# A change to a kernel

A Trainium2 kernel in raw Bass. Each change is traced through the code before it is run; then its result is given, and at the end why.

## The inputs

From the reference program:

~~~python
kernel_name = 'mk_decoder_postln_d1_seqx_r8_eb86b8'
~~~

The reference program's inputs, by name, type and shape:

~~~text
x: float32 [8, 128, 512]
ctx_4096: float32 [8, 128, 512]
mask_1x1xSxS2_ff0: float32 [1, 1, 128, 128]
L0_attn_w_in: float32 [1284, 512]
L0_attn_conv_w: float32 [768, 4]
L0_attn_conv_b: float32 [768]
L0_attn_A_log: float32 [4]
L0_attn_D: float32 [4]
L0_attn_dt_bias: float32 [4]
L0_attn_w_out: float32 [512, 512]
L0_attn_ln1_w: float32 [512]
L0_attn_ln2_w: float32 [512]
L0_attn_gate_w: float32 [1792, 512]
L0_attn_up_w: float32 [1792, 512]
L0_attn_down_w: float32 [512, 1792]
L0_xattn_Wq: float32 [4096, 512]
L0_xattn_Wk: float32 [1024, 512]
L0_xattn_Wv: float32 [1024, 512]
L0_xattn_Wo: float32 [512, 4096]
L0_xattn_q_norm_w: float32 [128]
L0_xattn_k_norm_w: float32 [128]
L0_ffn_router_w: float32 [4, 512]
L0_ffn_A: float32 [4, 16, 512]
L0_ffn_B: float32 [4, 512, 16]
~~~

## The kernel

This version passes the check below. Parts that the changes do not touch are left out, as marked.

~~~python
from contextlib import ExitStack
import concourse.bass as bass
from concourse import mybir
B, L, DM = 8, 128, 512
P = 128
KT = DM // P
HALF = 4
NTOK = HALF * L
NH, DSTATE, DCONV = 4, 128, 4
NCONV = 6
NPIECE = NCONV + NH
INTER = 1792
MLP_IT = INTER // (2 * P)
GROUPS, GH, HD = 8, 4, 128
NE, RANK = 4, 16
# ... lines 16 to 18 left out
def build_program(nc, x, ctx_t, mask, consts, fold_in, chan, rows, w_dt, w_in, w_out, w_gu, w_dn,
# ... lines 20 to 25 left out
    X = mybir.AxisListType.X
    ctx = ExitStack()
    with ctx:
        def sb(where, name, shape, dt=fp32):
            return where.enter_context(nc.sbuf_tensor(name, shape, dt))
        def sem(name):
            return ctx.enter_context(nc.semaphore(name))
        def f32(ap):
            return ap.bitcast(fp32)
        act_hi = sb(ctx, "act_hi", [P, KT, B * L], f32r)
        act_lo = sb(ctx, "act_lo", [P, KT, B * L], f32r)
        res = sb(ctx, "res", [P, B, DM])
# ... lines 38 to 42 left out
        ident, tri_half, strict = cst[:, 0:P], cst[:, P:2 * P], cst[:, 2 * P:3 * P]
# ... lines 44 to 50 left out
        rstd = sb(ctx, "rstd", [P, 48])
        bst = sb(ctx, "bst", [P, 2, 6])
        mv = sb(ctx, "mv", [P, 48, 2])
        with ExitStack() as m:
# ... lines 55 to 61 left out
            dt_sb = sb(m, "dt_sb", [P, B * NH])
# ... lines 63 to 69 left out
            zt = sb(m, "zt", [P, NH, B * L])
# ... lines 71 to 77 left out
        ctx_hi = sb(ctx, "ctx_hi", [P, KT, B * L], f32r)
        ctx_lo = sb(ctx, "ctx_lo", [P, KT, B * L], f32r)
        with ExitStack() as m:
            h_hi = sb(m, "h_hi", [P, 2, B * L], f32r)
            h_lo = sb(m, "h_lo", [P, 2, B * L], f32r)
            sg = sb(m, "sg", [P, 2, NTOK])
            hb = sb(m, "hb", [P, 2, NTOK])
            xre = sb(m, "xre", [P, B, DM])
        with ExitStack() as m:
# ... lines 87 to 103 left out
            ra_sb = sb(m, "ra_sb", [P, KT, NE + NE * RANK])
            bl_sb = sb(m, "bl_sb", [NE * RANK, DM])
            cmp_m = sb(m, "cmp_m", [P, 2, NE, NE])
            lg = sb(m, "lg", [P, B, NE])
            c1 = sb(m, "c1", [P, B, NE, NE])
            c2 = sb(m, "c2", [P, B, NE, NE])
            rank_t = sb(m, "rank_t", [P, B, NE])
            lmax = sb(m, "lmax", [P, B])
            ge = sb(m, "ge", [P, B, NE])
            gsum = sb(m, "gsum", [P, B])
            midt = sb(m, "midt", [NE * RANK, B, P])
            mr = sb(m, "mr", [P, B])
# ... lines 116 to 120 left out
            x2t = sb(m, "x2t", [P, 2, KT, P])
            mid = sb(m, "mid", [P, B, NE, RANK])
        bank = [ctx.enter_context(nc.psum_tensor(f"bank{i}", [P, 512], fp32)) for i in range(8)]
        ld_x = [sem(f"ld_x{b}") for b in range(B)]
# ... lines 125 to 136 left out
        n_ssq, n_var, n_rstd, n_x = sem("n_ssq"), sem("n_var"), sem("n_rstd"), sem("n_x")
        n_t, n_hi, n_lo, n_bn, n_mv = sem("n_t"), sem("n_hi"), sem("n_lo"), sem("n_bn"), sem("n_mv")
# ... lines 139 to 161 left out
        vch = sem("vch")
# ... lines 163 to 165 left out
        qtr_done, qp_done, qs_mm = sem("qtr_done"), sem("qp_done"), sem("qs_mm")
        qv_done, qr_done = sem("qv_done"), sem("qr_done")
        kv_mm, ksq_done, vhi_done, kraw_done = sem("kv_mm"), sem("ksq_done"), sem("vhi_done"), sem("kraw_done")
        kvar_done, kr_done, kn_done = sem("kvar_done"), sem("kr_done"), sem("kn_done")
        kt_mm, kt_ev = sem("kt_mm"), sem("kt_ev")
        s_mm, s_done, max_done, p_exp, p_rec, p_norm = (sem("s_mm"), sem("s_done"), sem("max_done"),
                                                        sem("p_exp"), sem("p_rec"), sem("p_norm"))
        pt_mm, pthi_done, ptlo_done = sem("pt_mm"), sem("pthi_done"), sem("ptlo_done")
        pv_mm, othi_done, otlo_done = sem("pv_mm"), sem("othi_done"), sem("otlo_done")
# ... lines 175 to 181 stand in the diff
        WKV_COL = 0
        WQ_COL = [1024, 1536, 3072, 3584]
        OUT_BANK = [6, 6, 6, 6, 6, 7, 6, 7]
# ... lines 185 to 190 stand in the diff
            return raw_b[:, (p - 4) * 512:(p - 3) * 512] if 4 <= p < 8 else raw_a[:, p % 8 * 512:(p % 8 + 1) * 512]
        @block.sync
        def _(sp_eng):
            def load_x(b):
                sp_eng.dma_start(res[:, b, :], x[b]).then_inc(ld_x[b], 16)
            def load_win(p):
                if p >= 8:
                    sp_eng.wait_ge(win_l, p - 7)
                sp_eng.dma_start(mamba_raw(p), w_in[p]).then_inc(ld_win[p % 8], 16)
# ... lines 200 to 244 left out
            sp_eng.wait_ge(n_x, 16)
# ... lines 246 to 262 left out
            sp_eng.wait_ge(n_x, 24)
            sp_eng.dma_start(mask_sb[:, :], mask).then_inc(ld_small[4], 16)
            sp_eng.dma_start(ra_sb[:, :, :], w_ra).then_inc(ld_lora[0], 16)
            sp_eng.dma_start(bl_sb[:, :], w_b).then_inc(ld_lora[1], 16)
# ... lines 267 to 276 left out
            with sp_eng.Fori(0, GROUPS - 1) as g:
                next_group(g)
            for b in range(B):
                sp_eng.wait_ge(n_x, 33 + b)
                sp_eng.dma_start(out[b], res[:, b, :]).then_inc(st_out, 16)
            sp_eng.wait_ge(st_out, 16 * B)
        @block.tensor
        def _(pe):
            mm = nc.tensor.matmul
            def mm3(o, l_hi, l_lo, r_hi, r_lo, first, last):
                mm(o, l_hi, r_hi, start=first, stop=False)
                mm(o, l_hi, r_lo, start=False, stop=False)
                return mm(o, l_lo, r_hi, start=False, stop=last)
            def norm_t(i, banks):
                pe.wait_ge(n_x, i + 1)
                if i >= 2:
                    pe.wait_ge(n_lo, i - 1)
                for k in range(KT):
                    t = nc.tensor.transpose(banks[i % 2][:, k * P:(k + 1) * P],
                                            xn[:, i % 2, k * P:(k + 1) * P], ident)
                t.then_inc(n_t, 1)
            order = [(n, p) for n in range(2) for p in range(NPIECE)]
            def in_step(f):
                n, p = order[f]
                pe.wait_ge(win_l, p + 1)
                pe.wait_ge(n_lo, 4 * n + 4)
# ... lines 303 to 308 left out
                for k in range(KT):
                    c0 = p * 512 + k * P
                    tok = slice(n * NTOK, (n + 1) * NTOK)
# ... lines 312 to 314 left out
            def dt_step(n):
                pe.wait_ge(dt_w, 2)
                pe.wait_ge(n_lo, 4 * n + 4)
# ... lines 318 to 324 left out
            def dt_turn(n):
                pe.wait_ge(dt_ev, n + 1)
                for j in range(HALF):
                    t = nc.tensor.transpose(bank[6][:, j * NH:(j + 1) * NH], dt_row[:, j * L:(j + 1) * L],
                                            ident[0:NH, 0:NH])
                t.then_inc(dt_t, 1)
            def ssm1(b):
                n, tok = b // HALF, slice(b % HALF * L, (b % HALF + 1) * L)
# ... lines 333 to 335 left out
                nc.tensor.transpose(bank[7][:, 0:P], xbc[:, n, 0, tok], ident).then_inc(xt_mm, 1)
# ... lines 337 to 339 left out
                mm(bank[2][:, :], strict, md[:, b % 2, :, :], start=True, stop=True).then_inc(cum_mm, 1)
                if b >= 2:
                    pe.wait_ge(att_done, b - 1)
                mm(bank[3 + b % 2][:, :], xbc[:, n, 1, tok], xbc[:, n, 2:6, tok], start=True, stop=True).then_inc(sc_mm, 1)
            def ssm2(b):
# ... lines 345 to 348 left out
                mm(bank[5][:, :], xtok[:, b % 2, :], att[:, :, :], start=True, stop=True).then_inc(y_mm, 1)
            def out_step(b):
# ... lines 351 to 354 left out
                elif b:
# ... lines 356 to 428 left out
            def dn_step(c, b):
# ... lines 430 to 434 left out
                elif b >= 2:
                    pe.wait_ge(o_add, 8 + 8 * c + b - 1)
                tok = slice(b * L, (b + 1) * L)
# ... lines 438 to 442 left out
            def kv_step(g, n, j):
# ... lines 444 to 450 left out
                tok = slice((4 * n + j) * L, (4 * n + j + 1) * L)
# ... lines 452 to 456 left out
            def mlp_step(c):
                first, last = (isinstance(c, int) and c == x for x in (0, MLP_IT - 1))
                if first:
                    pe.wait_ge(n_lo, 12)
# ... lines 461 to 465 left out
                if first:
                    pe.wait_ge(n_lo, 16)
                gu_step(c, 0, 1)
                gu_step(c, 1, 1)
                for b in range(B):
                    dn_step(c, b)
                    if last and b >= 3:
# ... lines 473 to 481 left out
            def q_step(g, n, h):
# ... lines 483 to 485 left out
                tok = slice(n * NTOK, (n + 1) * NTOK)
# ... lines 487 to 501 left out
            def qs_step(g, n):
# ... lines 503 to 506 left out
                mm(bank[7][:, 0:GH * 16], fold[:, :], qpart[:, n, :], start=True, stop=True).then_inc(qs_mm, 1)
            def kt_step(g, n):
                pe.wait_ge(kn_done, 2 * g + n + 1)
                wait_bank(g, 5 * n + 4)
                for j in range(HALF):
                    t = nc.tensor.transpose(bank[(5 * n + 4) % 2][:, j * P:(j + 1) * P], kraw[:, j, :], ident)
                t.then_inc(kt_mm, 1)
            def s_step(g, jj):
# ... lines 515 to 518 left out
                if not (isinstance(g, int) and t_i == 0):
                    pe.wait_ge(s_done, t_i)
                tok = slice(j * L, (j + 1) * L)
                for h in range(GH):
                    t = mm(bank[3][:, h * L:(h + 1) * L], q_t[:, n, h, tok], k_t[:, n, tok],
                           start=True, stop=True)
                t.then_inc(s_mm, 1)
            def pt_step(g, jj):
                t_i = 8 * g + jj
                pe.wait_ge(p_norm, t_i + 1)
                if not (isinstance(g, int) and t_i == 0):
                    pe.wait_ge(ptlo_done, t_i)
                for h in range(GH):
                    t = nc.tensor.transpose(bank[4][:, h * L:(h + 1) * L], pb[:, jj % 2, h, :], ident)
                t.then_inc(pt_mm, 1)
            def pv_step(g, jj):
                t_i = 8 * g + jj
                pe.wait_ge(ptlo_done, t_i + 1)
                if not (isinstance(g, int) and t_i == 0):
                    pe.wait_ge(otlo_done, t_i)
# ... lines 539 to 541 left out
            def d_step(g, jj):
                t_i = 8 * g + jj
                pe.wait_ge(otlo_done, t_i + 1)
                if not (isinstance(g, int) and t_i == 0):
                    pe.wait_ge(d_add, t_i)
                for h in range(GH):
                    hs = slice(h * L, (h + 1) * L)
                    c0 = WO_COL[h]
                    if jj == 0:
                        pe.wait_ge(wo_l, 4 * g + h + 1)
                    t = mm3(bank[6][:, :], ot_hi[:, hs], ot_lo[:, hs], w_hi[:, c0:c0 + 512],
                            w_lo[:, c0:c0 + 512], h == 0, h == GH - 1)
                t.then_inc(d_mm, 1)
            def slot(g, jj, lead=True, before=True):
# ... lines 556 to 567 left out
                pt_step(g, jj)
                if before:
                    d_step(*((g, jj - 1) if jj else (g - 1, 7)))
# ... lines 571 to 573 left out
            pe.wait_ge(n_lo, 20)
# ... lines 575 to 579 left out
            pe.wait_ge(n_lo, 24)
            q_step(0, 1, 0)
            pe.wait_ge(o_add, 8 + 8 * MLP_IT)
            pe.wait_ge(ld_small[7], 16)
            qs_step(0, 0)
            s_step(0, 0)
            slot(0, 0, before=False)
            with pe.Fori(0, GROUPS - 1) as g:
                for jj in range(1, 8):
                    slot(g, jj)
                slot(g + 1, 0)
            def lora_in(b):
# ... lines 592 to 600 stand in the diff
                pe.wait_ge(n_x, i + 1)
                if i >= 26:
                    pe.wait_ge(f_x2t, i - 25)
                for k in range(KT):
                    t = nc.tensor.transpose(tb[i % 2][:, k * P:(k + 1) * P], res[:, i - 24, k * P:(k + 1) * P],
                                            ident)
# ... lines 607 to 638 stand in the diff
                slot(last, jj, lead=False)
            pe.wait_ge(kt_ev, 2 * GROUPS)
            pe.wait_ge(q_ev, 8 * GROUPS)
# ... lines 642 to 661 stand in the diff
            A = nc.scalar.activation
            def square(i):
                if i < 8:
                    act.wait_ge(ld_x[i], 16)
                else:
                    act.wait_ge(o_add, i - 7)
                if i >= 1:
                    act.wait_ge(n_ssq, i)
                A(junk[:, :], res[:, i % 8, :], ACT.Square, accum_out=stat[:, i:i + 1]).then_inc(n_ssq, 1)
            def norm_hi(i, banks):
                act.wait_ge(n_t, i + 1)
                b = i % 8
                A(act_hi[:, :, b * L:(b + 1) * L], banks[i % 2][:, :].rearrange("p (k n) -> p k n", k=KT),
                  ACT.Copy).then_inc(n_hi, 1)
            def win_hi(p):
                act.wait_ge(ld_win[p % 8], 16 * (p // 8 + 1))
                A(w_hi[:, p * 512:(p + 1) * 512], mamba_raw(p), ACT.Copy).then_inc(win_h, 1)
# ... lines 679 to 686 left out
            A(wdt_hi[:, :], wdt_raw[:, :], ACT.Copy).then_inc(dt_w, 1)
# ... lines 688 to 690 left out
            A(a2[:, :], row_sb[:, 2 * DM:2 * DM + NH], ACT.Exp).then_inc(setup_a, 1)
# ... lines 692 to 694 left out
            def in_evac(f):
                n, p = order[f]
                act.wait_ge(in_mm, f + 1)
                if p < NCONV:
# ... lines 699 to 703 left out
                    A(pre[:, q % 2, :, DCONV - 1:], bank[f % 2][:, :].rearrange("p (s n) -> p s n", s=HALF),
# ... lines 705 to 707 left out
                    A(cbuf[:, q % 3, :], bank[f % 2][:, :], ACT.Identity,
                      bias=cw[:, NCONV * DCONV + p:NCONV * DCONV + p + 1],
                      scale=cw[:, p * DCONV + DCONV - 1:p * DCONV + DCONV]).then_inc(conv_ev, 1)
                else:
# ... lines 712 to 714 left out
                    A(th[:, 0, :], bank[f % 2][:, :], ACT.Tanh, scale=0.5).then_inc(z_th, 1)
            def conv_tanh(q):
# ... lines 717 to 719 left out
                A(th[:, 1 + q % 2, :], cbuf[:, q % 3, :], ACT.Tanh).then_inc(conv_th, 1)
            def dt_evac(n):
# ... lines 722 to 724 left out
                A(dt_row[:, :], bank[6][0:NH, :], ACT.Copy).then_inc(dt_ev, 1)
            def dt_exp(n):
                act.wait_ge(dt_a, n + 1)
                A(sp[:, 2, :], sp[:, 1, :], ACT.Exp).then_inc(dt_exp_done, 1)
            def x_evac(b):
# ... lines 730 to 732 left out
                A(xtok[:, b % 2, :], bank[7][:, 0:P], ACT.Copy).then_inc(xt_ev, 1)
            def decay(b):
# ... lines 735 to 739 left out
                for h in range(NH):
                    t = A(em[:, b % 2, h, :], bank[2][:, h * L:(h + 1) * L], ACT.Exp, scale=a2[:, h:h + 1])
                t.then_inc(exp_done, 1)
            def y_split(b):
# ... lines 744 to 746 left out
                A(y_hi[:, b % 4, :, :], yb[:, b % 2, :, :], ACT.Copy).then_inc(yhi_done, 1)
# ... lines 748 to 803 left out
            def wout_hi(k):
# ... lines 805 to 807 left out
                A(w_hi[:, OUT_COL + k * 512:OUT_COL + (k + 1) * 512], raw_b[:, k * 512:(k + 1) * 512],
# ... lines 809 to 824 left out
            def gu_hi(c, i):
# ... lines 826 to 830 left out
                A(w_hi[:, GU_COL + i * 512:GU_COL + (i + 1) * 512], raw_a[:, i * 512:(i + 1) * 512],
# ... lines 832 to 858 left out
            def silu(c, m_i):
# ... lines 860 to 862 left out
                A(sg[:, m_i % 2, :], bank[(2, 4)[m_i % 2]][:, :], ACT.Silu).then_inc(silu_done, 1)
            def h_split(c, m_i):
# ... lines 865 to 868 left out
                A(h_hi[:, k, n * NTOK:(n + 1) * NTOK], hb[:, m_i % 2, :], ACT.Copy).then_inc(hhi_done, 1)
            def ctx_split(i):
                act.wait_ge(ld_ctx[i % 2], 16 * (i // 2 + 1))
                if i == 0:
                    act.wait_ge(o_mm, 8)
                    act.wait_ge(n_x, 16)
                A(ctx_hi[:, i // 2, i % 2 * 512:(i % 2 + 1) * 512],
                  raw_b[:, 1024 + i % 2 * 512:1536 + i % 2 * 512], ACT.Copy).then_inc(cx_h, 1)
            def mlp_step(c):
                first, last = (isinstance(c, int) and c == x for x in (0, MLP_IT - 1))
                for m_i in range(4):
# ... lines 880 to 892 left out
                    if last and m_i == 1:
# ... lines 894 to 897 left out
                if not last:
                    for i in range(4):
                        gu_hi(c + 1, i)
            def wkv_hi(g, i):
# ... lines 902 to 906 left out
                A(w_hi[:, WKV_COL + i * 512:WKV_COL + (i + 1) * 512], raw_b[:, i * 512:(i + 1) * 512],
                  ACT.Copy).then_inc(wkv_h, 1)
            def wq_hi(g, h):
# ... lines 910 to 914 left out
                A(w_hi[:, WQ_COL[h]:WQ_COL[h] + 512], raw_a[:, h * 512:(h + 1) * 512],
                  ACT.Copy).then_inc(wq_h, 1)
            def wo_hi(g, h):
# ... lines 918 to 922 left out
                A(w_hi[:, WO_COL[h]:WO_COL[h] + 512], raw_b[:, h * 512:(h + 1) * 512], ACT.Copy)\
# ... lines 924 to 928 left out
            def q_evac(g, n, h):
# ... lines 930 to 933 left out
                A(q2[:, h % 2, :], bank[(5 * n + h) % 2][:, :], ACT.Square).then_inc(qsq_done, 1)
                if not (isinstance(g, int) and 8 * g + 4 * n < 8):
                    act.wait_ge(s_mm, 8 * g + 4 * n - 4)
                A(q_t[:, n, h, :], bank[(5 * n + h) % 2][:, :], ACT.Copy).then_inc(q_ev, 1)
            def kv_evac(g, n, j):
# ... lines 939 to 944 left out
                A(junk[:, 0:HD], kv_bank(g, n, j)[:, 0:HD], ACT.Square, accum_out=kv[:, 0, j:j + 1])\
# ... lines 946 to 948 left out
                A(v_hi[:, n, j, :], kv_bank(g, n, j)[:, HD:2 * HD], ACT.Copy).then_inc(vhi_done, 1)
            def kt_evac(g, n):
# ... lines 951 to 956 left out
                A(k_t[:, n, :], bank[(5 * n + 4) % 2][:, :], ACT.Copy, scale=qk_w[:, 0:1]).then_inc(kt_ev, 1)
            def softmax_exp(g, jj):
                t_i = 8 * g + jj
                act.wait_ge(max_done, t_i + 1)
                for h in range(GH):
                    t = A(pb[:, jj % 2, h, :], pb[:, jj % 2, h, :], ACT.Exp, bias=nmax[:, jj % 2, h:h + 1],
                          accum_out=psum_[:, jj % 2, h:h + 1])
                t.then_inc(p_exp, 1)
            def pt_evac(g, jj):
# ... lines 966 to 968 left out
                A(pt_hi[:, :], bank[4][:, :], ACT.Copy).then_inc(pthi_done, 1)
            def ot_evac(g, jj):
# ... lines 971 to 973 left out
                A(ot_hi[:, :], bank[5][:, :], ACT.Copy).then_inc(othi_done, 1)
# ... lines 975 to 998 left out
            def res_copy(i):
                act.wait_ge(n_x, i + 1)
                A(res[:, i - 16, :], xn[:, i % 2, :], ACT.Copy).then_inc(res_x, 1)
# ... lines 1002 to 1017 left out
            with act.Fori(0, GROUPS - 1) as g:
                for jj in range(1, 8):
                    slot(g, jj)
                slot(g + 1, 0, refill=False)
            def x2_evac(b):
                act.wait_ge(n_t, 25 + b)
                if b >= 2:
                    act.wait_ge(ra_mm, b - 1)
                A(x2t[:, b % 2, :, :], tb[b % 2][:, :].rearrange("p (k n) -> p k n", k=KT), ACT.Copy)\
                    .then_inc(f_x2t, 1)
# ... lines 1028 to 1065 stand in the diff
            TT = nc.gpsimd.tensor_tensor
            def lo(dst, src, hi, done):
                TT(dst, src, f32(hi), ALU.subtract).then_inc(done, 1)
            def rsqrt(i):
                pool.wait_ge(n_var, i + 1)
                TT(rstd[:, i:i + 1], var[:, i:i + 1], pow_m[:, 0:1], ALU.pow).then_inc(n_rstd, 1)
            def win_rest(p):
                pool.wait_ge(win_h, p + 1)
                s = slice(p * 512, (p + 1) * 512)
                lo(w_lo[:, s], mamba_raw(p), w_hi[:, s], win_l)
# ... lines 1076 to 1084 left out
            TT(diag_d[:, :, :], d2[:, :].unsqueeze(2).to_broadcast([P, NH, L]),
               ident.unsqueeze(1).to_broadcast([P, NH, L]), ALU.mult).then_inc(diag_done, 1)
            TT(qk_w[:, :], chan_sb[:, nq:nq + 1], chan_sb[:, nq + 1:nq + 2], ALU.mult).then_inc(setup_p, 1)
            for p in range(2, 6):
                win_rest(p)
            def decay_in(b):
# ... lines 1091 to 1096 left out
                TT(md[:, b % 2, :, :], dt_sb[:, b * NH:(b + 1) * NH].unsqueeze(2).to_broadcast([P, NH, L]),
                   tri_half.unsqueeze(1).to_broadcast([P, NH, L]), ALU.mult).then_inc(md_done, 1)
            def decay_out(b):
                pool.wait_ge(exp_done, b + 1)
                TT(em[:, b % 2, :, :], em[:, b % 2, :, :], md[:, b % 2, :, :], ALU.mult).then_inc(em_done, 1)
# ... lines 1102 to 1109 left out
            def wout_rest(k):
                pool.wait_ge(wout_h, k + 1)
                s = slice(OUT_COL + k * 512, OUT_COL + (k + 1) * 512)
# ... lines 1113 to 1129 left out
            def gu_rest(c, i):
                pool.wait_ge(gu_h, 4 * c + i + 1)
                s = slice(GU_COL + i * 512, GU_COL + (i + 1) * 512)
                lo(w_lo[:, s], raw_a[:, i * 512:(i + 1) * 512], w_hi[:, s], gu_l)
            def dn_rest(c, i):
                pool.wait_ge(dn_h, 2 * c + i + 1)
                s = slice(DN_COL + i * 512, DN_COL + (i + 1) * 512)
# ... lines 1137 to 1156 left out
            def add_x(b):
                pool.wait_ge(ld_xre[b // HALF], 16)
                pool.wait_ge(n_x, 9 + b)
                TT(res[:, b, :], res[:, b, :], xre[:, b, :], ALU.add).then_inc(x_add, 1)
            def mlp_step(c):
                first, last = (isinstance(c, int) and c == x for x in (0, MLP_IT - 1))
                for m_i in range(4):
                    k, n = m_i % 2, m_i // 2
                    pool.wait_ge(hhi_done, 4 * c + m_i + 1)
                    tok = slice(n * NTOK, (n + 1) * NTOK)
# ... lines 1167 to 1173 left out
                    if last and m_i == 1:
# ... lines 1175 to 1178 left out
                if not last:
                    for i in range(4):
                        gu_rest(c + 1, i)
            def wkv_rest(g, i):
                pool.wait_ge(wkv_h, 2 * g + i + 1)
                s = slice(WKV_COL + i * 512, WKV_COL + (i + 1) * 512)
                lo(w_lo[:, s], raw_b[:, i * 512:(i + 1) * 512], w_hi[:, s], wkv_l)
            def wq_rest(g, h):
                pool.wait_ge(wq_h, 4 * g + h + 1)
                s = slice(WQ_COL[h], WQ_COL[h] + 512)
                lo(w_lo[:, s], raw_a[:, h * 512:(h + 1) * 512], w_hi[:, s], wq_l)
            def wo_rest(g, h):
                pool.wait_ge(wo_h, 4 * g + h + 1)
                s = slice(WO_COL[h], WO_COL[h] + 512)
# ... lines 1193 to 1197 left out
            def q_rsqrt(g, n):
                u = 2 * g + n
                pool.wait_ge(qv_done, u + 1)
                if not (isinstance(g, int) and u < 2):
                    pool.wait_ge(s_done, 4 * u - 4)
                TT(qr[:, 4 * n:4 * n + 4, :].rearrange("p h j -> p (h j)"),
                   qv[:, 4 * n:4 * n + 4, :].rearrange("p h j -> p (h j)"), pow_m[:, 0:4 * HALF], ALU.pow)\
                    .then_inc(qr_done, 1)
            def k_rsqrt(g, n):
# ... lines 1207 to 1209 left out
                TT(kv[:, 2, :], kv[:, 1, :], pow_m[:, 0:HALF], ALU.pow).then_inc(kr_done, 1)
            def p_scale(g, jj):
                pool.wait_ge(p_rec, 8 * g + jj + 1)
                TT(pb[:, jj % 2, :, :], pb[:, jj % 2, :, :],
                   prec[:, jj % 2, :].unsqueeze(2).to_broadcast([P, GH, L]), ALU.mult).then_inc(p_norm, 1)
# ... lines 1215 to 1248 left out
            last = GROUPS - 1
# ... lines 1250 to 1259 left out
        def _(dve):
            V = nc.vector
            TT, STT, TS = V.tensor_tensor, V.scalar_tensor_tensor, V.tensor_scalar
            count = [0]
            def link(ins):
                count[0] += 1
                ins.then_inc(vch, 1)
                dve.wait_ge(vch, count[0])
            def lo(dst, src, hi, done):
                TT(dst, src, f32(hi), ALU.subtract).then_inc(done, 1)
            def rms_var(i):
                dve.wait_ge(n_ssq, i + 1)
                TS(var[:, i:i + 1], stat[:, i:i + 1], 1.0 / DM, EPS, ALU.mult, ALU.add).then_inc(n_var, 1)
            def rms_x(i):
# ... lines 1274 to 1278 left out
                STT(xn[:, i % 2, :], res[:, i % 8, :], rstd[:, i:i + 1],
                    row_sb[:, i // 8 * DM:(i // 8 + 1) * DM], ALU.mult, ALU.mult).then_inc(n_x, 1)
# ... lines 1281 to 1286 left out
            V.memset(pre[:, :, :, :], 0.0).then_inc(setup_v, 1)
            V.memset(pow_m[:, :], -0.5).then_inc(setup_v, 1)
# ... lines 1289 to 1300 left out
            TT(wdt_lo[:, :], wdt_raw[:, :], f32(wdt_hi[:, :]), ALU.subtract).then_inc(dt_w, 1)
            dve.wait_ge(ld_small[2], 16)
            dve.wait_ge(ld_small[5], 16)
            TS(cw[:, :], chan_sb[:, 0:NCONV * DCONV + NCONV], 0.5, None, ALU.mult)
            TS(d2[:, :], row_sb[:, 2 * DM + NH:2 * DM + 2 * NH], 0.5, None, ALU.mult).then_inc(setup_v, 1)
            norm_lo(3, nb)
            dve.wait_ge(setup_a, 1)
            TS(a2[:, :], a2[:, :], -2.0, None, ALU.mult)
            V.tensor_copy(sp[:, 6, 0:NH], row_sb[:, 2 * DM + 2 * NH:2 * DM + 3 * NH]).then_inc(setup_v, 1)
            def conv(q, beside=None):
# ... lines 1311 to 1313 left out
                for k in (2, 1, 0):
                    t = STT(c, pre[:, q % 2, :, k:k + L], cw[:, p * DCONV + k:p * DCONV + k + 1], c,
                            ALU.mult, ALU.add)
                    if k == 0:
                        t.then_inc(conv_c, 1)
                    elif k == 1 and beside:
# ... lines 1320 to 1324 left out
                    else:
                        link(t)
            def conv_silu(q):
                dve.wait_ge(conv_th, q + 1)
                STT(xbc[:, q // NCONV, q % NCONV, :], th[:, 1 + q % 2, :], 1.0, cbuf[:, q % 3, :],
                    ALU.add, ALU.mult).then_inc(conv_out, 1)
            def z_silu(i):
# ... lines 1332 to 1334 left out
                STT(zt[:, h, n * NTOK:(n + 1) * NTOK], th[:, 0, :], 1.0, bank[f % 2][:, :], ALU.add, ALU.mult)\
                    .then_inc(z_out, 1)
            def dt_in(n):
                dve.wait_ge(dt_t, n + 1)
                bias = sp[:, 6, 0:NH].unsqueeze(1).to_broadcast([P, HALF, NH])
                link(TT(sp[:, 0, :].rearrange("p (b h) -> p b h", h=NH),
                        bank[6][:, 0:HALF * NH].rearrange("p (b h) -> p b h", h=NH), bias, ALU.add))
                link(TS(sp[:, 1, :], sp[:, 0, :], 0.0, None, ALU.min))
                link(TS(sp[:, 0, :], sp[:, 0, :], 0.0, None, ALU.max))
                link(TT(sp[:, 3, :], sp[:, 1, :], sp[:, 0, :], ALU.subtract))
                V.tensor_copy(sp[:, 1, :], sp[:, 3, :]).then_inc(dt_a, 1)
            def dt_out(n):
                dve.wait_ge(dt_exp_done, n + 1)
                link(TS(sp[:, 3, :], sp[:, 2, :], 2.0, None, ALU.add))
                link(V.reciprocal(sp[:, 4, :], sp[:, 3, :]))
                link(TT(sp[:, 3, :], sp[:, 2, :], sp[:, 4, :], ALU.mult))
                link(TT(sp[:, 4, :], sp[:, 3, :], sp[:, 3, :], ALU.mult))
                link(TS(sp[:, 5, :], sp[:, 4, :], 2.0 / (2 * ATANH_TERMS + 1), None, ALU.mult))
                for k in range(ATANH_TERMS - 1, 0, -1):
                    link(STT(sp[:, 5, :], sp[:, 5, :], 2.0 / (2 * k + 1), sp[:, 4, :], ALU.add, ALU.mult))
                link(STT(sp[:, 5, :], sp[:, 5, :], 2.0, sp[:, 3, :], ALU.add, ALU.mult))
                TT(dt_sb[:, n * HALF * NH:(n + 1) * HALF * NH], sp[:, 5, :], sp[:, 0, :], ALU.add)\
                    .then_inc(dt_done, 1)
            def att_mul(b):
# ... lines 1359 to 1364 left out
                link(TT(att[:, :, :], em[:, b % 2, :, :], bank[3 + b % 2][:, :].rearrange("p (h n) -> p h n", h=NH),
                        ALU.mult))
                TT(att[:, :, :], att[:, :, :], diag_d[:, :, :], ALU.add).then_inc(att_done, 1)
            def y_out(b):
# ... lines 1369 to 1372 left out
                TT(yb[:, b % 2, :, :], zt[:, :, b * L:(b + 1) * L],
                   bank[5][:, :].rearrange("p (h n) -> p h n", h=NH), ALU.mult).then_inc(y1_done, 1)
            def add_res(i, b, o):
                dve.wait_ge(o_mm, i + 1)
                TT(res[:, b, :], res[:, b, :], bank[o][:, :], ALU.add).then_inc(o_add, 1)
# ... lines 1378 to 1456 left out
            add_res(5, 5, OUT_BANK[5])
            rms_var(13)
            norm_lo(10, tb)
            rms_x(12)
            add_res(6, 6, OUT_BANK[6])
            rms_var(14)
            norm_lo(11, tb)
            rms_x(13)
            add_res(7, 7, OUT_BANK[7])
# ... lines 1466 to 1476 stand in the diff
                TS(var[:, i:i + 1], mv[:, i, 1:2], EPS, None, ALU.add).then_inc(n_var, 1)
            def ln_x(i):
                b = i % 8
                dve.wait_ge(n_rstd, i + 1)
                dve.wait_ge(n_t, i - 1)
                TS(xn[:, i % 2, :], res[:, b, :], mv[:, i, 0:1], rstd[:, i:i + 1], ALU.subtract, ALU.mult)\
                    .then_inc(n_x, 1)
            def ctx_rest(i):
                dve.wait_ge(cx_h, i + 1)
                cs = slice(i % 2 * 512, (i % 2 + 1) * 512)
                lo(ctx_lo[:, i // 2, cs], raw_b[:, 1024 + i % 2 * 512:1536 + i % 2 * 512],
                   ctx_hi[:, i // 2, cs], cx_l)
            def v_rest(g, n, j):
# ... lines 1490 to 1494 left out
                V.tensor_copy(kraw[:, j, :], kv_bank(g, n, j)[:, 0:HD]).then_inc(kraw_done, 1)
            def mlp_step(c):
                first, last = (isinstance(c, int) and c == x for x in (0, MLP_IT - 1))
                for m_i in range(4):
# ... lines 1499 to 1502 left out
                    TT(hb[:, m_i % 2, :], sg[:, m_i % 2, :], bank[(3, 5)[m_i % 2]][:, :], ALU.mult)\
# ... lines 1504 to 1513 left out
                for b in range(B):
# ... lines 1515 to 1520 left out
                    if last:
                        dve.wait_ge(o_add, 9 + 8 * c + b)
                        ln_stats(16 + b)
# ... lines 1524 to 1533 left out
            def k_var(g, n):
# ... lines 1535 to 1537 left out
                TS(kv[:, 1, :], kv[:, 0, :], 1.0 / HD, EPS, ALU.mult, ALU.add).then_inc(kvar_done, 1)
            def k_norm(g, n):
                dve.wait_ge(kr_done, 2 * g + n + 1)
                dve.wait_ge(kraw_done, 8 * g + 4 * n + 4)
                TT(kraw[:, :, :], kraw[:, :, :], kv[:, 2, :].unsqueeze(2).to_broadcast([P, HALF, HD]), ALU.mult)\
                    .then_inc(kn_done, 1)
            def q_part(g, n, h):
# ... lines 1545 to 1548 left out
                V.transpose(q2t[:, :], q2[:, h % 2, :]).then_inc(qtr_done, 1)
                dve.wait_ge(qtr_done, i + 1)
                V.tensor_reduce(qpart[:, n, h * 16:(h + 1) * 16], q2t[:, :].rearrange("p (t d) -> p t d", d=32),
                                X, ALU.add).then_inc(qp_done, 1)
            def q_var(g, n):
# ... lines 1554 to 1557 left out
                for tb in range(4):
                    rows_ = slice(32 * tb, 32 * tb + 32)
                    t = TS(qv[rows_, 4 * n:4 * n + 4, :].rearrange("p h j -> p (h j)"),
                           bank[7][rows_, 0:GH * 16].rearrange("p (c t) -> p c t", t=4)[:, :, tb],
                           HD * EPS, None, ALU.add)
                t.then_inc(qv_done, 1)
            def softmax_max(g, jj):
# ... lines 1565 to 1570 left out
                for h in range(GH):
                    t = STT(pb[:, jj % 2, h, :], bank[3][:, h * L:(h + 1) * L], qr[:, 4 * n + h, j:j + 1],
                            mask_sb[:, :], ALU.mult, ALU.add)
                t.then_inc(s_done, 1)
                dve.wait_ge(s_done, t_i + 1)
                V.tensor_reduce(nmax[:, jj % 2, :], pb[:, jj % 2, :, :], X, ALU.max, negate=True)\
                    .then_inc(max_done, 1)
            def softmax_rec(g, jj):
                dve.wait_ge(p_exp, 8 * g + jj + 1)
                V.reciprocal(prec[:, jj % 2, :], psum_[:, jj % 2, :]).then_inc(p_rec, 1)
            def pt_rest(g, jj):
                dve.wait_ge(pthi_done, 8 * g + jj + 1)
                lo(pt_lo[:, :], bank[4][:, :], pt_hi[:, :], ptlo_done)
            def ot_rest(g, jj):
                dve.wait_ge(othi_done, 8 * g + jj + 1)
                lo(ot_lo[:, :], bank[5][:, :], ot_hi[:, :], otlo_done)
            def add_out(g, jj):
                t_i = 8 * g + jj
                dve.wait_ge(d_mm, t_i + 1)
                TT(res[:, jj, :], res[:, jj, :], bank[6][:, :], ALU.add).then_inc(d_add, 1)
            def slot(g, jj, lead=True, before=True):
# ... lines 1592 to 1596 left out
                if j < 3:
# ... lines 1598 to 1601 left out
                    pt_rest(g, jj)
# ... lines 1603 to 1605 left out
                else:
                    pt_rest(g, jj)
# ... lines 1608 to 1610 left out
                if before:
                    add_out(*((g, jj - 1) if jj else (g - 1, 7)))
                softmax_rec(*turn)
                if j == 2:
                    q_var(pg, pn)
                ot_rest(g, jj)
# ... lines 1617 to 1630 left out
            softmax_rec(0, 0)
            slot(0, 0, before=False)
            with dve.Fori(0, GROUPS - 1) as g:
                for jj in range(1, 8):
                    slot(g, jj)
                slot(g + 1, 0)
            def ln2(i):
                b = i % 8
                dve.wait_ge(n_rstd, i + 1)
                TS(res[:, b, :], res[:, b, :], mv[:, i, 0:1], rstd[:, i:i + 1], ALU.subtract, ALU.mult).then_inc(n_x, 1)
            def last_mean(b):
# ... lines 1642 to 1683 stand in the diff
            link(t)
            for e in range(NE):
                if e:
                    t = V.memset(cmp_m[:, 0, e, 0:e], 1.0)
                if e < NE - 1:
                    t = V.memset(cmp_m[:, 1, e, e + 1:NE], 1.0)
            link(t)
# ... lines 1691 to 1713 stand in the diff
                dve.wait_ge(d_add, 8 * last + b + 1)
                ln_stats(24 + b)
                if b:
                    ln2(23 + b)
# ... lines 1718 to 1741 stand in the diff
           L0_attn_D, L0_attn_dt_bias, L0_attn_w_out, L0_attn_ln1_w, L0_attn_ln2_w, L0_attn_gate_w,
           L0_attn_up_w, L0_attn_down_w, L0_xattn_Wq, L0_xattn_Wk, L0_xattn_Wv, L0_xattn_Wo,
           L0_xattn_q_norm_w, L0_xattn_k_norm_w, L0_ffn_router_w, L0_ffn_A, L0_ffn_B):
    import numpy as np
    import concourse.bacc as bacc
    from concourse.bass_utils import run_bass_kernel_spmd
    a = np.asarray
    def pieces(w, cols):
        n = w.shape[0] // cols
# ... lines 1751 to 1756 left out
    w_q = pieces(L0_xattn_Wq, P).reshape(GROUPS, GH, P, 512).transpose(0, 2, 1, 3).reshape(GROUPS, P, 2048)
    wk, wv = (a(w).reshape(GROUPS, HD, KT, P).transpose(0, 3, 2, 1) for w in (L0_xattn_Wk, L0_xattn_Wv))
    w_o = a(L0_xattn_Wo).T.reshape(GROUPS, GH, HD, DM).transpose(0, 2, 1, 3).reshape(GROUPS, P, 2048)
# ... lines 1760 to 1762 left out
    arrays = {
        "x": a(x),
        "ctx_t": a(ctx_4096).reshape(B * L, KT, P).transpose(1, 2, 0),
# ... lines 1766 to 1779 left out
        "w_kv": np.concatenate([wk, wv], 3).reshape(GROUPS, P, 1024),
        "w_o": w_o,
        "w_ra": np.concatenate([a(L0_ffn_router_w), a(L0_ffn_A).reshape(NE * RANK, DM)], 0)
                  .reshape(NE + NE * RANK, KT, P).transpose(2, 1, 0),
        "w_b": a(L0_ffn_B).transpose(0, 2, 1).reshape(NE * RANK, DM),
# ... lines 1785 to 1793 left out
~~~

## The check

Each version is built for the chip and then run in the instruction-level simulator with its race detector on. The run must end, and the outputs must be finite and agree with the reference within bounds. A version can fail by a data race, a semaphore race, a deadlock, NaN or inf, wrong values, a read of memory that it has not written, or a refusal by the build. The simulator fills memory that was never written with NaN and refuses most reads of bytes that still belong to an earlier tile.

## Change 1, to the kernel above

~~~diff
--- before.py
+++ after.py
@@ -175,7 +175,7 @@
         d_mm, d_add = sem("d_mm"), sem("d_add")
         f_x2t, ra_mm, lg_done, f_exp, mid_done = (sem("f_x2t"), sem("ra_mm"), sem("lg_done"),
                                                   sem("f_exp"), sem("mid_done"))
-        mt_mm, mt_ev, dl_mm, dl_add, mr_done = sem("mt_mm"), sem("mt_ev"), sem("dl_mm"), sem("dl_add"), sem("mr_done")
+        mt_mm, mt_ev, dl_mm, mr_done = sem("mt_mm"), sem("mt_ev"), sem("dl_mm"), sem("mr_done")
         block = ctx.enter_context(nc.Block())
         OUT_COL = 0
         DN_COL, GU_COL = 2048, 3072
@@ -185,6 +185,13 @@
         WQ_SLOT = {1: (0, 1), 3: (2,), 4: (3,)}
         WO_COL = [2048, 2560, 4096, 4608]
         RAC = NE + NE * RANK
+        GATES = [(0, 4), (4, 6), (6, 8)]
+        DL_BANK = [4, 5, 6, 7, 0, 1, 4, 5]
+        RA_BANK = [2, 7, 3]
+        def gates_of(b):
+            return 0 if b < 4 else 1 if b < 6 else 2
+        def ra_bank(i):
+            return bank[RA_BANK[i]][:, 0:(GATES[i][1] - GATES[i][0]) * RAC].rearrange("p (b c) -> p b c", c=RAC)
         def kv_bank(g, n, j):
             return bank[2 + j % 2] if isinstance(g, int) and g == n == 0 else bank[2]
         def mamba_raw(p):
@@ -592,9 +599,12 @@
                 if b == 0:
                     pe.wait_ge(ld_lora[0], 16)
                 pe.wait_ge(f_x2t, b + 1)
-                o = bank[(2, 7)[b // 4]]
+                if b == 6:
+                    pe.wait_ge(s_done, 8 * GROUPS)
+                i = gates_of(b)
+                o, c = bank[RA_BANK[i]], b - GATES[i][0]
                 for k in range(KT):
-                    t = mm(o[:, b % 4 * RAC:(b % 4 + 1) * RAC], x2t[:, b % 2, k, :], ra_sb[:, k, :],
+                    t = mm(o[:, c * RAC:(c + 1) * RAC], x2t[:, b % 2, k, :], ra_sb[:, k, :],
                            start=(k == 0), stop=(k == KT - 1))
                 t.then_inc(ra_mm, 1)
             def f_norm_t(i):
@@ -607,32 +617,39 @@
                 t.then_inc(n_t, 1)
             def mt_step(i):
                 pe.wait_ge(mid_done, i + 1)
-                for b in range(4 * i, 4 * i + 4):
-                    t = nc.tensor.transpose(bank[(2, 7)[i]][0:NE * RANK, b % 4 * P:(b % 4 + 1) * P],
+                if i:
+                    pe.wait_ge(mt_ev, i)
+                b0, b1 = GATES[i]
+                for b in range(b0, b1):
+                    t = nc.tensor.transpose(bank[2][0:NE * RANK, (b - b0) * P:(b - b0 + 1) * P],
                                             mid[:, b, :, :].rearrange("p e r -> p (e r)"), ident)
                 t.then_inc(mt_mm, 1)
             def dl_step(b):
+                pe.wait_ge(mt_ev, gates_of(b) + 1)
                 if b == 0:
                     pe.wait_ge(ld_lora[1], 16)
-                    pe.wait_ge(s_done, 8 * GROUPS)
                     pe.wait_ge(ptlo_done, 8 * GROUPS)
-                pe.wait_ge(mt_ev, b // 4 + 1)
-                if b >= 2:
-                    pe.wait_ge(dl_add, b - 1)
-                mm(bank[3 + b % 2][:, :], midt[:, b, :], bl_sb[:, :], start=True, stop=True)\
-                    .then_inc(dl_mm, 1)
+                elif b == 1:
+                    pe.wait_ge(otlo_done, 8 * GROUPS)
+                elif b == 2:
+                    pe.wait_ge(d_add, 8 * GROUPS)
+                elif b == 3:
+                    pe.wait_ge(mid_done, 2)
+                elif b in (4, 5):
+                    pe.wait_ge(f_x2t, 8)
+                    pe.wait_ge(n_lo, 24)
+                elif b >= 6:
+                    pe.wait_ge(n_x, 33 + b - 6)
+                o = bank[DL_BANK[b]]
+                mm(o[:, :], midt[:, b, :], bl_sb[:, :], start=True, stop=False)
+                mm(o[:, :], ident, res[:, b, :], start=False, stop=True).then_inc(dl_mm, 1)
             def last_slot(jj, fill):
-                if jj == 4:
-                    d_step(last, 3)
                 if jj < 7:
                     s_step(last, jj + 1)
-                pt_step(last, jj)
                 for step, b in fill:
                     step(b)
-                if jj > 4:
-                    d_step(last, jj - 1)
-                if jj == 7:
-                    mt_step(0)
+                pt_step(last, jj)
+                d_step(last, jj - 1)
                 pv_step(last, jj)
             last = GROUPS - 1
             for jj in range(1, 4):
@@ -642,20 +659,22 @@
             pe.wait_ge(qv_done, 2 * GROUPS)
             last_slot(4, ((f_norm_t, 24), (f_norm_t, 25)))
             last_slot(5, ((lora_in, 0), (f_norm_t, 26), (lora_in, 1), (f_norm_t, 27)))
-            last_slot(6, ((lora_in, 2), (lora_in, 3), (f_norm_t, 28)))
-            last_slot(7, ((lora_in, 4), (f_norm_t, 29)))
-            dl_step(0)
+            last_slot(6, ((lora_in, 2), (f_norm_t, 28), (lora_in, 3)))
+            last_slot(7, ((f_norm_t, 29), (lora_in, 4)))
             lora_in(5)
             d_step(last, 7)
-            dl_step(1)
+            mt_step(0)
             f_norm_t(30)
+            dl_step(0)
             lora_in(6)
             f_norm_t(31)
+            dl_step(1)
             lora_in(7)
-            dl_step(2)
-            dl_step(3)
             mt_step(1)
-            for b in range(4, 8):
+            for b in range(2, 5):
+                dl_step(b)
+            mt_step(2)
+            for b in range(5, 8):
                 dl_step(b)
         @block.scalar
         def _(act):
@@ -1028,38 +1047,44 @@
             def last_norm(b):
                 act.wait_ge(n_rstd, 33 + b)
                 act.wait_ge(mr_done, b + 1)
-                A(res[:, b, :], res[:, b, :], ACT.Identity, bias=mr[:, b:b + 1], scale=rstd[:, 32 + b:33 + b])\
+                A(res[:, b, :], bank[DL_BANK[b]][:, :], ACT.Identity, bias=mr[:, b:b + 1],
+                  scale=rstd[:, 32 + b:33 + b])\
                     .then_inc(n_x, 1)
             def gate_exp(i):
                 act.wait_ge(lg_done, i + 1)
-                A(ge[:, 4 * i:4 * i + 4, :], ge[:, 4 * i:4 * i + 4, :], ACT.Exp).then_inc(f_exp, 1)
+                tl = slice(*GATES[i])
+                A(ge[:, tl, :], ge[:, tl, :], ACT.Exp).then_inc(f_exp, 1)
             def mt_evac(i):
                 act.wait_ge(mt_mm, i + 1)
-                A(midt[:, 4 * i:4 * i + 4, :], bank[(2, 7)[i]][0:NE * RANK, :].rearrange("p (b n) -> p b n", b=4),
+                b0, b1 = GATES[i]
+                A(midt[:, b0:b1, :], bank[2][0:NE * RANK, 0:(b1 - b0) * P].rearrange("p (b n) -> p b n", n=P),
                   ACT.Copy).then_inc(mt_ev, 1)
             last = GROUPS - 1
             for jj in range(1, 4):
                 slot(last, jj, lead=False, refill=False)
             def last_slot(jj, tiles):
+                for b in tiles:
+                    x2_evac(b)
                 pt_evac(last, jj)
                 if jj < 7:
                     softmax_exp(last, jj + 1)
-                for b in tiles:
-                    x2_evac(b)
-                if jj == 7:
-                    mt_evac(0)
+                else:
+                    gate_exp(0)
                 ot_evac(last, jj)
             last_slot(4, (0, 1))
             last_slot(5, (2, 3))
             last_slot(6, (4,))
-            gate_exp(0)
             last_slot(7, (5,))
+            mt_evac(0)
             x2_evac(6)
+            gate_exp(1)
             x2_evac(7)
-            gate_exp(1)
+            mt_evac(1)
             last_norm(0)
-            mt_evac(1)
-            for b in range(1, B):
+            gate_exp(2)
+            last_norm(1)
+            mt_evac(2)
+            for b in range(2, B):
                 last_norm(b)
         @block.gpsimd
         def _(pool):
@@ -1466,11 +1491,11 @@
             rms_var(15)
             norm_lo(12, tb)
             rms_x(14)
-            def ln_stats(i):
+            def ln_stats(i, src=None):
                 b = i % 8
                 if i >= 18:
                     dve.wait_ge(n_mv, i - 17)
-                V.bn_stats(bst[:, i % 2, :], res[:, b, :]).then_inc(n_bn, 1)
+                V.bn_stats(bst[:, i % 2, :], res[:, b, :] if src is None else src).then_inc(n_bn, 1)
                 dve.wait_ge(n_bn, i - 15)
                 V.bn_aggr(mv[:, i, :], bst[:, i % 2, :]).then_inc(n_mv, 1)
                 dve.wait_ge(n_mv, i - 15)
@@ -1642,42 +1667,44 @@
                 dve.wait_ge(n_rstd, 33 + b)
                 STT(mr[:, b:b + 1], mv[:, 32 + b, 0:1], -1.0, rstd[:, 32 + b:33 + b], ALU.mult, ALU.mult)\
                     .then_inc(mr_done, 1)
+            def gates_max(i):
+                tl = slice(*GATES[i])
+                nt = GATES[i][1] - GATES[i][0]
+                dve.wait_ge(ra_mm, GATES[i][1])
+                link(V.tensor_copy(lg[:, tl, :], ra_bank(i)[:, :, 0:NE]))
+                link(V.tensor_reduce(lmax[:, tl], lg[:, tl, :], X, ALU.max))
+                TT(ge[:, tl, :], lg[:, tl, :], lmax[:, tl].unsqueeze(2).to_broadcast([P, nt, NE]), ALU.subtract)\
+                    .then_inc(lg_done, 1)
             def gates_rank(i):
-                tl = slice(4 * i, 4 * i + 4)
-                ps = bank[(2, 7)[i]][:, 0:4 * RAC].rearrange("p (b c) -> p b c", b=4)
-                dve.wait_ge(ra_mm, 4 * i + 4)
-                link(V.tensor_copy(lg[:, tl, :], ps[:, :, 0:NE]))
-                own = lg[:, tl, :].unsqueeze(3).to_broadcast([P, 4, NE, NE])
-                other = lg[:, tl, :].unsqueeze(2).to_broadcast([P, 4, NE, NE])
+                tl = slice(*GATES[i])
+                nt = GATES[i][1] - GATES[i][0]
+                own = lg[:, tl, :].unsqueeze(3).to_broadcast([P, nt, NE, NE])
+                other = lg[:, tl, :].unsqueeze(2).to_broadcast([P, nt, NE, NE])
                 TT(c1[:, tl, :, :], other, own, ALU.is_ge)
                 link(TT(c2[:, tl, :, :], other, own, ALU.is_gt))
-                TT(c1[:, tl, :, :], c1[:, tl, :, :], cmp_m[:, 0, :, :].unsqueeze(1).to_broadcast([P, 4, NE, NE]),
+                TT(c1[:, tl, :, :], c1[:, tl, :, :], cmp_m[:, 0, :, :].unsqueeze(1).to_broadcast([P, nt, NE, NE]),
                    ALU.mult)
                 link(TT(c2[:, tl, :, :], c2[:, tl, :, :],
-                        cmp_m[:, 1, :, :].unsqueeze(1).to_broadcast([P, 4, NE, NE]), ALU.mult))
+                        cmp_m[:, 1, :, :].unsqueeze(1).to_broadcast([P, nt, NE, NE]), ALU.mult))
                 link(TT(c1[:, tl, :, :].rearrange("p b e f -> p (b e f)"), c1[:, tl, :, :].rearrange("p b e f -> p (b e f)"),
                         c2[:, tl, :, :].rearrange("p b e f -> p (b e f)"), ALU.add))
-                V.tensor_reduce(rank_t[:, tl, :].rearrange("p b e -> p (b e)"),
-                                c1[:, tl, :, :].rearrange("p b e f -> p (b e) f"), X, ALU.add)
-                link(V.tensor_reduce(lmax[:, tl], lg[:, tl, :], X, ALU.max))
-                TT(ge[:, tl, :], lg[:, tl, :], lmax[:, tl].unsqueeze(2).to_broadcast([P, 4, NE]), ALU.subtract)\
-                    .then_inc(lg_done, 1)
+                link(V.tensor_reduce(rank_t[:, tl, :].rearrange("p b e -> p (b e)"),
+                                     c1[:, tl, :, :].rearrange("p b e f -> p (b e) f"), X, ALU.add))
             def gates_mid(i):
-                tl = slice(4 * i, 4 * i + 4)
-                ps = bank[(2, 7)[i]][:, 0:4 * RAC].rearrange("p (b c) -> p b c", b=4)
+                tl = slice(*GATES[i])
+                nt = GATES[i][1] - GATES[i][0]
                 dve.wait_ge(f_exp, i + 1)
                 fl = ge[:, tl, :].rearrange("p b e -> p (b e)")
                 link(STT(fl, rank_t[:, tl, :].rearrange("p b e -> p (b e)"), 1.5, fl, ALU.is_lt, ALU.mult))
                 link(V.tensor_reduce(gsum[:, tl], ge[:, tl, :], X, ALU.add))
                 link(V.reciprocal(gsum[:, tl], gsum[:, tl]))
                 link(TS(gsum[:, tl], gsum[:, tl], LORA_SCALE, None, ALU.mult))
-                link(TT(ge[:, tl, :], ge[:, tl, :], gsum[:, tl].unsqueeze(2).to_broadcast([P, 4, NE]), ALU.mult))
-                TT(mid[:, tl, :, :], ps[:, :, NE:].rearrange("p b (e r) -> p b e r", e=NE),
-                   ge[:, tl, :].unsqueeze(3).to_broadcast([P, 4, NE, RANK]), ALU.mult).then_inc(mid_done, 1)
-            def add_delta(b):
+                link(TT(ge[:, tl, :], ge[:, tl, :], gsum[:, tl].unsqueeze(2).to_broadcast([P, nt, NE]), ALU.mult))
+                TT(mid[:, tl, :, :], ra_bank(i)[:, :, NE:].rearrange("p b (e r) -> p b e r", e=NE),
+                   ge[:, tl, :].unsqueeze(3).to_broadcast([P, nt, NE, RANK]), ALU.mult).then_inc(mid_done, 1)
+            def out_stats(b):
                 dve.wait_ge(dl_mm, b + 1)
-                TT(res[:, b, :], res[:, b, :], bank[3 + b % 2][:, :], ALU.add).then_inc(dl_add, 1)
-                dve.wait_ge(dl_add, b + 1)
+                ln_stats(32 + b, bank[DL_BANK[b]][:, :])
             for e in range(NE):
                 V.memset(cmp_m[:, 0, e, :], 0.0)
                 t = V.memset(cmp_m[:, 1, e, :], 0.0)
@@ -1691,23 +1718,24 @@
             last = GROUPS - 1
             def last_slot(jj):
                 b = jj - 1
-                if jj == 4:
-                    add_out(last, b)
                 if jj < 7:
                     softmax_max(last, jj + 1)
+                    pt_rest(last, jj)
+                    softmax_rec(last, jj + 1)
+                    add_out(last, b)
+                    dve.wait_ge(d_add, 8 * last + b + 1)
+                    ln_stats(24 + b)
+                    ot_rest(last, jj)
                 else:
+                    pt_rest(last, jj)
+                    gates_max(0)
+                    gates_rank(0)
+                    add_out(last, b)
+                    ot_rest(last, jj)
                     gates_mid(0)
-                pt_rest(last, jj)
-                if jj < 7:
-                    softmax_rec(last, jj + 1)
-                if jj > 4:
-                    add_out(last, b)
-                dve.wait_ge(d_add, 8 * last + b + 1)
-                ln_stats(24 + b)
-                ot_rest(last, jj)
+                    dve.wait_ge(d_add, 8 * last + b + 1)
+                    ln_stats(24 + b)
                 ln2(24 + b)
-                if jj == 6:
-                    gates_rank(0)
             for jj in range(1, 4):
                 slot(last, jj, lead=False)
                 b = jj - 1
@@ -1718,24 +1746,22 @@
             ln2(26)
             for jj in range(4, 8):
                 last_slot(jj)
-            add_delta(0)
             add_out(last, 7)
             dve.wait_ge(d_add, 8 * GROUPS)
             ln_stats(31)
-            ln_stats(32)
+            gates_max(1)
             ln2(31)
-            add_delta(1)
-            ln_stats(33)
+            gates_rank(1)
+            gates_mid(1)
+            out_stats(0)
+            gates_max(2)
             last_mean(0)
-            gates_rank(1)
-            add_delta(2)
-            ln_stats(34)
-            last_mean(1)
-            gates_mid(1)
-            for b in range(3, B):
-                add_delta(b)
-                ln_stats(32 + b)
-                last_mean(b - 1)
+            gates_rank(2)
+            gates_mid(2)
+            for b in range(1, B):
+                out_stats(b)
+                if b > 1:
+                    last_mean(b - 1)
             last_mean(7)
 _OUT = ((B, L, DM), "float32")
 def kernel(x, ctx_4096, mask_1x1xSxS2_ff0, L0_attn_w_in, L0_attn_conv_w, L0_attn_conv_b, L0_attn_A_log,
~~~

### Trace

1. Hunks in order.
   - The semaphore `dl_add` goes. `GATES`, `DL_BANK`, `RA_BANK`, `gates_of` and `ra_bank` arrive.
   - `lora_in` now writes bank 2 (b 0-3), bank 7 (4-5) and bank 3 (6-7), with an `s_done` wait at b = 6.
   - `mt_step` writes only bank 2, in three batches. `dl_step` gets a bank per tile, new waits and a second matmul `ident` x `res[b]`. PE `last_slot` puts the fill before `pt_step`, and `d_step` after it.
   - The PE tail is reordered.
   - ACT: `last_norm` reads PSUM, gate pieces are resized, and `last_slot` and the tail are reordered.
   - DVE: `ln_stats` takes a source, `gates_rank` splits into `gates_max` and `gates_rank`, `add_delta` becomes `out_stats`, and the order changes.

2. Does any use of `dl_add` survive? Its printed uses were in `dl_step` and `add_delta`, and both are rewritten. The left-out lines cannot be inspected for it.

3. Slot 4 on PE: `s_step(5)`, `f_norm_t(24)` and `(25)` (n_x 25, 26), `pt_step(4)`, `d_step(3)`, `pv_step(4)`. DVE has run `ln2(24)`, `(25)` and `(26)` before its slot 4. ACT does `x2_evac(0)` and `(1)` on n_t 25 and 26, then `pt_evac(4)`. DVE does max(5), `pt_rest(4)`, rec(5), `add_out(3)`. The last needs `d_step(3)`, which needs otlo_done 60, given in slot 3, and d_add 59, from `add_out(2)`. It closes.

4. Slot 5: `lora_in(0)` needs f_x2t 1. `f_norm_t(26)` needs n_x 27 and f_x2t 1. `f_norm_t(27)` needs n_x 28, from `ln2(27)`, the end of DVE slot 4. ACT `x2_evac(3)` needs n_t 28 and ra_mm 2, both issued before `pt_step(5)`. Slot 6: `f_norm_t(28)` needs n_x 29 from `ln2(28)`, and `x2_evac(4)` needs ra_mm 3 from `lora_in(2)`. No cycle appears.

5. Slot 7: `f_norm_t(29)` needs n_x 30, from the end of DVE slot 6. `x2_evac(5)` needs ra_mm 4. DVE runs `pt_rest(7)`, then `gates_max(0)` on ra_mm 4. ACT `gate_exp(0)` follows `pt_evac(7)` and needs lg_done 1. Could `ot_evac(7)` behind it block DVE? `ot_rest(7)` comes after `gates_max(0)`, so the exp is already released; `gates_mid(0)` then finds f_exp 1. `add_out(6)` needs `d_step(6)`, which PE issues before `pv_step(7)`.

6. Tail, first half. PE: `lora_in(5)` (f_x2t 6), `d_step(7)` (otlo 64), `mt_step(0)` (mid_done 1), `f_norm_t(30)` (n_x 31), `dl_step(0)` (mt_ev 1), `lora_in(6)` (f_x2t 7), `f_norm_t(31)` (n_x 32, f_x2t 6). ACT: `mt_evac(0)`, `x2_evac(6)` (n_t 31, ra_mm 5), `gate_exp(1)` (lg_done 2). DVE reaches `gates_max(1)` with ra_mm 6 from `lora_in(5)`, then `ln2(31)`. All producers precede their consumers.

7. Tail, second half. `lora_in(7)` needs f_x2t 8, which needs ra_mm 6 and n_t 32. `mt_step(1)` needs mid_done 2; DVE gives it before `out_stats(0)`. `gates_max(2)` needs ra_mm 8. `gates_mid(2)` needs f_exp 3. ACT reaches `gate_exp(2)` after `mt_evac(1)` (mt_mm 2) and `last_norm(0)` (mr_done 1, given before `gates_rank(2)`). ACT then waits in `last_norm(1)` for mr_done 2: DVE's loop at b = 2 needs dl_mm 3, and `dl_step(2)` needs only d_add 64 and mt_ev 1. `dl_step(6)` needs mt_ev 3 from `mt_evac(2)`, which follows `last_norm(1)`, and n_x 33. `dl_step(7)` needs n_x 34. The loop gives `last_mean(1)` to `(6)`, then `(7)`. No deadlock on the printed lines.

8. Does the Pool queue, unseen in its last part, still suit? The DVE order of `softmax_rec(jj+1)`, then `ln_stats(24+b)`, and the rising order of `ln_stats` 30, 31, 32 are kept. The exact Pool order is left out.

9. Bank 2: `mt_step(0)` overwrites logits whose last reader is `gates_mid(0)`; mid_done 1 covers it. `mt_step(1)` waits mt_ev 1 and `mt_step(2)` waits mt_ev 2. Bank 3: `lora_in(6)` waits s_done 64, after the last softmax read. Both its tiles finish before `gates_max(2)`, and start=True of tile 7, issued after tile 6's last matmul, clears only the bits beside finished data.

10. Delta banks.
    - Bank 4 waits ptlo_done 64; `pt_rest` follows pthi, so both readers are done.
    - Bank 5 waits otlo_done 64, and bank 6 waits d_add 64.
    - Bank 7 at b = 3 waits mid_done 2, the last read by `gates_mid(1)`; `q_var` was covered by qv_done 16 before slot 4.
    - Banks 0 and 1 wait f_x2t 8. The definition of `tb` is left out; no printed live use of 2-7 in these slots leaves it another place.
    - Bank 4 again at b = 6: n_x 33 is `last_norm(0)`, and n_x 34 frees bank 5. ACT reads a delta bank only after mr_done, so after the stats read; the two readers do not meet in one bank.

11. The accumulation: start=True over 128 columns of `midt` with K = 64, then start=False with `ident` K = 128, same 128 partitions and 512 columns, back to back. The Trainium skill (PSUM page) says the second adds where bits are set, and the first set them. All operands are fp32 SBUF. The sum is res + delta, the old value.

12. Who owns `res[b]` at that read? `ln2(24+b)` wrote it, and PE passed n_x 25+b in `f_norm_t`. Tile 7 comes after `f_norm_t(31)`. The overwrite in `last_norm(b)` follows dl_mm through the stats, n_rstd and mr_done.

13. n_x has two incrementers, DVE and ACT. Could `last_norm(0)` meet PE's wait for 32? It needs mr_done 1, which DVE posts after `ln2(31)` and after several linked waits. The Trainium skill calls the VectorE queue strict FIFO, and the linked waits stand between. The counts stay 32, then 33.

14. DVE read-after-write: `gates_max` links the copy and the reduce. `gates_rank` now links `rank_t`, which `gates_mid` reads. `c1` before `c2` is covered by the link on `c2`. `ge` goes DVE, lg_done, ACT, f_exp, DVE. Slices of 4, 2 and 2 cover all eight tiles, and the broadcasts use `nt`.

15. Legality: `bn_stats` reads 512 fp32 from one bank, ACT reads PSUM and writes SBUF, and `gates_mid` has one PSUM input. `mt_evac` reads 64 partitions of 2 or 4 blocks of 128, matching `midt[:, b0:b1, :]`.

16. Nothing found fails. The riskiest new access is `dl_step(6)` and `(7)` reusing banks 4 and 5, closed by `pe.wait_ge(n_x, 33 + b - 6)`; next is the tail's cross-engine order, traced without a cycle. The remaining doubt is in left-out Pool and `tb` lines. The forecast is a pass.

Verdict before the run: it passes the check (chance of passing: 87 in 100).

### Result

The version passed the check. It also gave the right result on a Trainium2 chip.

## Why change 1 passed

A near version failed with a data race:

~~~text
PsumBankConflict: PSUM bank conflict (core 0): DVE READ(bank7) and the earlier PE WRITE(bank7) both use PSUM bank 7, partitions 0-31, and nothing orders them: the earlier instruction is PE instruction #4654 and engine DVE is only synchronized with PE instructions through #4640.
Prior Instruction I-2600 :  PE Matmult out=[dt.float32@bank7_set+136:[[512, 128], [1, 68]]] in=[dt.float32@ra_sb_set+204:[[272, 128], [1, 68]], dt.float32@x2t_set+384:[[1024, 128], [1, 128]]] start_tensor_calc=False stop_tensor_calc=True tile_size=(128, 128) tile_position=(0, 0)  update:S[ra_mm]++1
[cut]
~~~

From that version to this one:

~~~diff
--- before.py
+++ after.py
@@ -187,10 +187,10 @@
         RAC = NE + NE * RANK
         GATES = [(0, 4), (4, 6), (6, 8)]
-        DL_BANK = [3, 4, 5, 6, 0, 1, 3, 4]
+        DL_BANK = [4, 5, 6, 7, 0, 1, 4, 5]
+        RA_BANK = [2, 7, 3]
         def gates_of(b):
             return 0 if b < 4 else 1 if b < 6 else 2
         def ra_bank(i):
-            b0, b1 = GATES[i]
-            return bank[(2, 7)[b0 // 4]][:, b0 % 4 * RAC:((b1 - 1) % 4 + 1) * RAC].rearrange("p (b c) -> p b c", c=RAC)
+            return bank[RA_BANK[i]][:, 0:(GATES[i][1] - GATES[i][0]) * RAC].rearrange("p (b c) -> p b c", c=RAC)
         def kv_bank(g, n, j):
             return bank[2 + j % 2] if isinstance(g, int) and g == n == 0 else bank[2]
@@ -600,7 +600,10 @@
                     pe.wait_ge(ld_lora[0], 16)
                 pe.wait_ge(f_x2t, b + 1)
-                o = bank[(2, 7)[b // 4]]
+                if b == 6:
+                    pe.wait_ge(s_done, 8 * GROUPS)
+                i = gates_of(b)
+                o, c = bank[RA_BANK[i]], b - GATES[i][0]
                 for k in range(KT):
-                    t = mm(o[:, b % 4 * RAC:(b % 4 + 1) * RAC], x2t[:, b % 2, k, :], ra_sb[:, k, :],
+                    t = mm(o[:, c * RAC:(c + 1) * RAC], x2t[:, b % 2, k, :], ra_sb[:, k, :],
                            start=(k == 0), stop=(k == KT - 1))
                 t.then_inc(ra_mm, 1)
@@ -626,10 +629,11 @@
                 if b == 0:
                     pe.wait_ge(ld_lora[1], 16)
-                    pe.wait_ge(s_done, 8 * GROUPS)
                     pe.wait_ge(ptlo_done, 8 * GROUPS)
+                elif b == 1:
+                    pe.wait_ge(otlo_done, 8 * GROUPS)
                 elif b == 2:
-                    pe.wait_ge(otlo_done, 8 * GROUPS)
+                    pe.wait_ge(d_add, 8 * GROUPS)
                 elif b == 3:
-                    pe.wait_ge(d_add, 8 * GROUPS)
+                    pe.wait_ge(mid_done, 2)
                 elif b in (4, 5):
                     pe.wait_ge(f_x2t, 8)
~~~

The easiest place to break was the second router batch. DVE `gates_max(1)` and `gates_mid(1)` read tiles 4 and 5 in bank 7. Meanwhile PE runs ahead to `lora_in(6)`, which waits for `f_x2t` 7 and `s_done` 64, not for any of those reads. What keeps this legal is `RA_BANK = [2, 7, 3]`: tiles 6 and 7 go to bank 3. There `pe.wait_ge(s_done, 8 * GROUPS)` puts the writes after the last softmax read, and `gates_max(2)` reads only after `ra_mm` 8.

The near version chose `bank[(2, 7)[b // 4]]`. Its message names a write at `bank7_set+136`, which is 2 * 68, with `x2t_set+384`: tile 6, k = 3. DVE had synchronized with PE only through #4640, short of #4654. The DVE reader is not named; likely it is `gates_max(1)` or `gates_mid(1)`, since batch 1 waits only for `ra_mm` 6. Different columns do not help: the rule, from the PSUM skill page and the message, is exclusion by bank and 32-partition quadrant.

Bank 3 now holds logits, so `DL_BANK` leaves it. Its new use of bank 7 at b = 3 is held by `pe.wait_ge(mid_done, 2)`, after the last batch 1 read. The near version already held banks 5 and 6 with `otlo_done` and `d_add`; those waits moved with the banks to b = 1 and b = 2. Variants without those waits: not run.

The trace in hindsight. Steps 9 and 10 decided it: bank 3 behind `s_done` 64, and bank 7 behind `mid_done` 2. Step 9 never says why tiles 6 and 7 must leave bank 7, the point the near run exposes, and step 16 ranks the reuse of banks 4 and 5 as riskiest instead. Step 13 leans on queue order; a firmer close is that `last_mean(0)` follows `gates_max(2)`, which needs `ra_mm` 8, hence `f_norm_t(31)` and `n_x` 32. Step 8 rested on left-out Pool lines, and step 10 guessed where `tb` lies; the pass settles both for the simulator. The order traced in steps 3 to 7 held without deadlock, and the chip result was right.

To carry over. When batches are split so that PE fills a later one while DVE still reads an earlier one, check that they lie in different PSUM banks or that a wait covers the last read; disjoint columns do not suffice. Then recheck every other user of each bank that was reassigned.
